# A change to a kernel

A Trainium2 kernel in raw Bass for eight cores. Each change is traced through the code before it is run; then its result is given, and at the end why.

## The inputs

From the reference program:

~~~python
kernel_name = 'mk_macaron_d1_jaxref_4096_70c49c'
~~~

The reference program's inputs, by name, type and shape, before any split over the cores:

~~~text
L0_attn_x: float32 [2, 4096, 4096]
L0_attn_Wq: float32 [4096, 4096]
L0_attn_Wk: float32 [128, 4096]
L0_attn_Wv: float32 [128, 4096]
L0_attn_Wo: float32 [4096, 4096]
L0_ffn_W_base: float32 [4096, 4096]
L0_ffn_b_base: float32 [4096]
L0_ffn_W_router: float32 [8, 4096]
L0_ffn_A: float32 [8, 16, 4096]
L0_ffn_B: float32 [8, 4096, 16]
~~~

## The kernel

This version passes the check below. Parts that the changes do not touch are left out, as marked.

~~~python
import numpy as np
import concourse.bass as bass
import concourse.mybir as mybir
from concourse.bass_utils import run_bass_kernel_spmd
from contextlib import ExitStack
F32 = mybir.dt.float32
BF16 = mybir.dt.bfloat16
AX = mybir.AxisListType
ALU = mybir.AluOpType
ACT = mybir.ActivationFunctionType
D = 4096
NC = 32
# ... lines 13 to 17 left out
SCALE = 1.0 / float(np.sqrt(128.0))
EPS = 1e-5
AW = 56784
def resh(ap, shape):
    names = [chr(97 + i) for i in range(len(shape))]
    return ap.rearrange("p (" + " ".join(names) + ") -> p " + " ".join(names),
                        **{n: s for n, s in zip(names, shape)})
class Region:
    def __init__(self, t, off, words):
        self.t, self.off, self.end = t, off, off + words
    def f32(self, words, shape=None):
        o = self.off
        self.off += words
        assert self.off <= self.end, (self.off, self.end)
        ap = self.t[:, o:o + words]
        return resh(ap, shape) if shape else ap
    def bf16(self, n, shape=None):
        ap = self.f32((n + 1) // 2).bitcast(BF16)
        return resh(ap, shape) if shape else ap
    def sub(self, words):
        o = self.off
        self.off += words
        assert self.off <= self.end, (self.off, self.end)
        return Region(self.t, o, words)
    def again(self):
        return Region(self.t, self.off, self.end - self.off)
# ... lines 44 to 50 stand in the diff
    wo_h = dt("wo", [NC, 128, D])
    wk_h = dt("wk", [128, D])
    wv_h = dt("wv", [128, D])
    wa_h = dt("wa", [128, D])
    wr_h = dt("wr", [128, NC * 8])
# ... lines 56 to 68 left out
    PS = E(nc.psum_tensor("PS", [128, 4096], F32))
    bank = lambda b: PS[:, b * 512:(b + 1) * 512]
    bankh = lambda b: PS[:, b * 512:(b + 1) * 512].bitcast(BF16)
    tk = lambda t: slice(t * 512, (t + 1) * 512)
    root = Region(arena, 0, AW)
    cst = root.sub(1488)
    XCR = [root.sub(8192) for _ in range(3)]
    OR = root.sub(16384)
    WR = [root.sub(2048) for _ in range(3)]
    SGR = root.sub(4096)
    KVR = root.sub(4096)
    xc = [r.again().bf16(NC * 512, (NC, 512)) for r in XCR]
    wring = [r.bf16(NC * 128, (NC, 128)) for r in WR]
    stg_r = SGR.again()
    stg = [stg_r.f32(2048) for _ in range(2)]
    idb = cst.bf16(128)
    onesb = cst.bf16(128)
    onesf = cst.f32(128)
    one1 = cst.f32(1)
    eps1 = cst.f32(1)
    eps4 = cst.f32(1)
    bh = cst.f32(NC)
# ... lines 91 to 93 left out
    eyef = cst.f32(128)
# ... lines 95 to 98 left out
    msk = cst.f32(32, (4, 8))
    m1 = cst.f32(4)
    m2 = cst.f32(4)
    dm = cst.f32(4)
    p1 = cst.f32(4)
# ... lines 104 to 130 stand in the diff
    OT = OR.again().bf16(2 * H * 512, (2, H, 512))
    x1r = XCR[1].again()
    f2 = dict(ar=x1r.bf16(NC * 136, (NC, 136)), bb=x1r.bf16(D),
              xs=[x1r.f32(512) for _ in range(4)], tmp=[x1r.f32(512) for _ in range(2)],
              hw=x1r.bf16(OWN))
    kv2 = KVR.again()
    f2.update(acc1=kv2.f32(1024), acc2=kv2.f32(1024), sqs=[kv2.f32(512) for _ in range(2)],
              rh=kv2.f32(1024))
    FF = {"f1": f1, "wo": f2, "f2": f2}
# ... lines 140 to 152 left out
    x2v = XCR[2].again().f32(8192)
    xbuf = [KVR.again().f32(4096), x2v[:, 0:4096], x2v[:, 4096:8192], SGR.again().f32(4096)]
    up0 = XCR[0].again().f32(8192)
    x2s = [up0[:, 4096 + k * 1024:4096 + (k + 1) * 1024] for k in range(4)]
    x2s += [x2v[:, k * 1024:(k + 1) * 1024] for k in range(8)]
# ... lines 158 to 170 stand in the diff
    C = {n: 0 for n in NAMES}
    def up(name, key, by=1):
        C[name] += by
        T[name, key] = C[name]
        return S[name], by
# ... lines 176 to 182 stand in the diff
    HALF = {key: m for m, key in enumerate(halves)}
    def half_src(key):
        k, hf = key
        cols = slice(hf * 2048, (hf + 1) * 2048)
        if k in ("wa", "wa2"):
# ... lines 188 to 201 left out
    def half_dst(key):
        k, hf = key
# ... lines 204 to 221 left out
    EV = [("f1",) + p for p in order1] + [("wo",) + p for p in ordero] + [("f2",) + p for p in order2]
# ... lines 223 to 232 left out
    for of in range(32):
        tile_last[of] = ("mk", ("f1", of, 2 if of < 29 else 1))
        tile_last[TO + of] = ("mout", ("wo", of, 1))
        tile_last[TF + of] = ("mk", ("f2", of, 1))
    tile_last[TK] = ("mkv", (1, 0))
# ... lines 238 to 248 stand in the diff
    for n in range(48):
        x1_after.append([])
        while nx < 48 and nx - (8 if nx < 36 else 4) <= n:
            x1_after[n].append(nx)
            nx += 1
# ... lines 254 to 286 left out
    def sync(sy):
        sy.dma_start(out=eyef, in_=eye_h).then_inc(*up("cst", 0, 16))
        sy.dma_start(out=bh, in_=bb_h).then_inc(*up("cst", 1, 16))
        sy.dma_start(out=vmf, in_=vm_h).then_inc(*up("cst", 2, 16))
        sy.dma_start(out=a01, in_=a01_h).then_inc(*up("cst", 3, 16))
        sy.dma_start(out=rst, in_=wr_h).then_inc(*up("cst", 4, 16))
        def half(*key):
            m = HALF[key]
# ... lines 295 to 313 stand in the diff
            stage, of, t = EV[n]
            k = n % 4
            if stage == "wo" and n - 96 < 4:
                sy.wait_ge(*at("mq", NU - 1))
            elif n >= 4:
                sy.wait_ge(*at("st%d" % k, n - 4))
                before, before_of, _ = EV[n - 4]
                if before != "f2":
                    sy.wait_ge(*at("sq", n - 4))
                    if before_of < 29:
                        sy.wait_ge(*at("acc", ("a1", n - 4)))
            if stage == "f2":
                m = EN["wo", of, t]
                sy.wait_ge(*at("st%d" % (m % 4), m))
            src = {"f1": xr_h, "wo": x1h, "f2": x2h}[stage]
            sy.dma_start(out=FF[stage]["xs"][k], in_=src[t, of]).then_inc(*up("xs%d" % k, n, 16))
        def x1_load(n):
            t, c = x1_seq[n]
            k = x1_slot[n]
            earlier = [j for j in range(n) if x1_slot[j] == k]
            if earlier:
                sy.wait_ge(*at(c1(earlier[-1]), earlier[-1]))
            for of in (c, c + 1):
                m = EN["f1", of, t]
# ... lines 338 to 374 stand in the diff
        tile(4)
        tile(5)
        n = 13
        for of in range(3, 29):
            if of + 3 < 32:
                tile(of + 3)
            for t in range(3):
                residual(n)
# ... lines 383 to 405 left out
        def table(t, j, earlier):
            sy.wait_ge(*at("mk", ("f1", 31, 1)))
            if earlier is not None:
                sy.wait_ge(*at("tables", (earlier, 1)))
            sy.dma_start(out=csr[2 * j], in_=cos_h[t]).then_inc(*up("cs%d" % j, (t, 0), 16))
            sy.dma_start(out=csr[2 * j + 1], in_=sin_h[t]).then_inc(*up("cs%d" % j, (t, 1), 16))
# ... lines 412 to 426 left out
        def x2_load(n):
            t, c = x2_seq[n]
            k = x2_slot[n]
            if n >= 20:
                sy.wait_ge(*at(c2(n - 8), n - 8))
# ... lines 432 to 452 left out
        for of in range(1, 29):
# ... lines 454 to 501 left out
        for of in range(3, 32):
            if of > 3 and of + 3 < 32:
                tile(TF + of + 3)
            for t in range(2):
                if (of, t) != (3, 0):
                    residual(n)
                    n += 1
            if of == 3:
                tile(TF + 6)
# ... lines 511 to 525 stand in the diff
            f = FF[stage]
            xs = f["xs"][n % 4]
            dst = {"f1": x1h, "wo": x2h, "f2": out_h}[stage]
            q.wait_ge(*at("evac", n))
            q.dma_start(out=dst[t, of], in_=xs).then_inc(*up("st%d" % (n % 4), n, 16))
            if sums:
                a1 = f["acc1"][:, tk(t)]
                a2 = f["acc2"][:, tk(t)]
                if (stage, t) in last_sum:
                    q.wait_ge(*at("acc", ("a2", last_sum[stage, t])))
                q.tensor_tensor(a1, a1, xs, ALU.add).then_inc(*up("acc", ("a1", n)))
# ... lines 537 to 554 stand in the diff
        def center1(first, count):
            for n in range(first, first + count):
                if n % 4 == 3:
                    t, c = x1_seq[n]
                    q.wait_ge(*at("rg%d" % x1_slot[n], n))
                    q.wait_ge(*at("meanback", ("f1", t)))
                    q.wait_ge(*at("mk", ("f1", 31, t)))
                    q.tensor_tensor(xc[t][:, c:c + 2, :], resh(ring4[x1_slot[n]], (2, 512)),
                                    f1["acc1"][:, tk(t)].unsqueeze(1).broadcast_to([128, 2, 512]),
                                    ALU.subtract).then_inc(*up("c1p", n))
# ... lines 565 to 580 left out
        for u in range(NU):
# ... lines 582 to 584 left out
            q.tensor_tensor(qrb[u % 2], rt1[u % 2], rt2[u % 2], ALU.add).then_inc(*up("qadd", u))
        q.wait_ge(*at("acczero", "wo"))
        q.drain()
        store("wo", 0, 0)
        store("wo", 0, 1)
        for of in range(1, 29):
            for t in range(2):
                store("wo", of, t)
        def center2(first, count):
            for n in range(first, first + count):
                if n % 4 == 3:
# ... lines 596 to 604 left out
                    q.tensor_tensor(xc3[t][:, c:c + 2, :], resh(x2s[x2_slot[n]], (2, 512)),
                                    f2["acc1"][:, tk(t)].unsqueeze(1).broadcast_to([128, 2, 512]),
                                    ALU.subtract).then_inc(*up("c2p", n))
# ... lines 608 to 617 left out
        for of, t in order2:
# ... lines 619 to 621 left out
    def scalar(a):
        def cast(*key, parts=1, behind=None):
            m = HALF[key]
            k, hf = key
            if behind is not None:
                a.wait_ge(*behind)
            a.wait_ge(*at("stg%d" % (m % 2), m))
            if not isinstance(k, str) and k >= 3 and hf == 0:
                a.wait_ge(*at(*tile_last[k - 3]))
            src, dst = resh(stg[m % 2], (16, 128)), half_dst(key)
            n = 16 // parts
            for j in range(parts - 1):
                a.activation(dst[:, j * n:(j + 1) * n, :], src[:, j * n:(j + 1) * n, :], ACT.Copy)
            a.activation(dst[:, 16 - n:16, :], src[:, 16 - n:16, :], ACT.Copy).then_inc(*up("cast", m))
# ... lines 636 to 663 stand in the diff
        def sq(stage, of, t):
            n = EN[stage, of, t]
            f = FF[stage]
            a.wait_ge(*at("evac", n))
            if stage == "wo" and n - 96 < 2:
                a.wait_ge(*at("acczero", "wo"))
            elif n >= 2:
                a.wait_ge(*at("acc", ("a2", n - 2)))
            a.activation(f["sqs"][n % 2], f["xs"][n % 4], ACT.Square).then_inc(*up("sq", n))
        def late(stage, of, t):
# ... lines 674 to 676 left out
            a.wait_ge(*at("evac", n))
            ps, po, pt = EV[n - 2]
            if po < 29:
                a.wait_ge(*at("acc", ("a2", n - 2)))
            else:
                a.wait_ge(*at("mstat", (ps, pt, po - 29)))
            a.activation(s[:, 0:512], f["xs"][n % 4], ACT.Copy)
            a.activation(s[:, 512:1024], f["xs"][n % 4], ACT.Square).then_inc(*up("sq", n))
        def stat(stage, t, mb):
            f = FF[stage]
# ... lines 687 to 727 stand in the diff
            for t in range(3):
                sq("f1", of, t)
        tile(31)
        late("f1", 29, 2)
# ... lines 732 to 744 left out
        def rs1(t):
            a2 = f1["acc2"][:, tk(t)]
            a.wait_ge(*at("varback", ("f1", t)))
            a.activation(a2, a2, ACT.Ln, bias=eps1, scale=1.0).then_inc(*up("ln", ("f1", t)))
            a.wait_ge(*at("ln", ("f1", t)))
            a.activation(a2, a2, ACT.Exp, scale=-0.5).then_inc(*up("rs1", t))
# ... lines 751 to 755 left out
        def ocopy(u):
# ... lines 757 to 763 left out
            a.activation(OT[:, u % 2, u // 2, :], bankh(7)[:, 0:512], ACT.Copy).then_inc(*up("ocopy", u))
        def sigmoid(u, k):
# ... lines 766 to 768 left out
            a.activation(sgb[u % 2][:, k * 512:(k + 1) * 512], bank(sc_bank(u, k)), ACT.Sigmoid,
                         scale=SCALE).then_inc(*up("sig", (u, k)))
# ... lines 771 to 783 left out
        for of in range(1, 29):
# ... lines 785 to 809 left out
        def rs2(t):
            rh = f2["rh"][:, tk(t)]
            a.wait_ge(*at("varback", ("wo", t)))
            a.activation(rh, f2["acc2"][:, tk(t)], ACT.Ln, bias=eps4, scale=4.0).then_inc(*up("ln", ("wo", t)))
            a.wait_ge(*at("ln", ("wo", t)))
            a.activation(rh, rh, ACT.Exp, scale=-0.5).then_inc(*up("rs1", ("wo", t)))
# ... lines 816 to 824 left out
        for of in range(3, 30):
            if of > 3:
                tile(TF + of + 2)
            if of == 3:
                tile(TF + 5)
    def vector(v):
        v.memset(onesb, 1.0 / D)
# ... lines 832 to 852 stand in the diff
            v.wait_ge(*at("mlow", (stage, t, 3)))
            v.tensor_copy(ltm, arv[:, :, 128:136])
            v.drain()
            v.reduce_max(m1, ltm, axis=AX.X)
            v.drain()
            v.tensor_tensor(eq1, ltm, b8(m1), ALU.is_equal)
            v.drain()
            v.scalar_tensor_tensor(msk, eq1, -1e30, ltm, ALU.mult, ALU.add)
            v.drain()
# ... lines 862 to 871 stand in the diff
            v.drain()
            v.tensor_tensor(eq1, eq1, eq2, ALU.add)
            v.drain()
            h4 = resh(hwt, (4, 8, 16))
            if (stage, t) != ("f1", 0):
                v.wait_ge(*at("mhwt", (stage, t - 1) if t > 0 else ("f1", 2)))
            for p in range(3):
                v.tensor_tensor(h4[:, p], resh(arv[:, p, 0:128], (8, 16)),
                                eq1[:, p, :].unsqueeze(2).broadcast_to([128, 8, 16]), ALU.mult)
            v.tensor_tensor(h4[:, 3], resh(arv[:, 3, 0:128], (8, 16)),
                            eq1[:, 3, :].unsqueeze(2).broadcast_to([128, 8, 16]),
                            ALU.mult).then_inc(*up("hwt", (stage, t)))
        def evac(stage, of, t):
            key = (stage, of, t)
            n = EN[key]
            f = FF[stage]
            xs = f["xs"][n % 4]
            b = bank(bank_of(key))
            v.wait_ge(*at("mout", key))
# ... lines 891 to 898 stand in the diff
                v.scalar_tensor_tensor(xs, b, bh[:, of:of + 1], xs, ALU.add, ALU.add).then_inc(*up("evac", n))
        def varback(stage, t, sb):
            a2 = FF[stage]["acc2"][:, tk(t)]
# ... lines 902 to 920 stand in the diff
        def center1(first, count):
            for n in range(first, first + count):
                if n % 4 != 3:
                    t, c = x1_seq[n]
                    v.wait_ge(*at("rg%d" % x1_slot[n], n))
                    if n % 16 == 0:
                        v.wait_ge(*at("meanback", ("f1", t)))
                        v.wait_ge(*at("mk", ("f1", 31, t)))
                    v.tensor_tensor(xc[t][:, c:c + 2, :], resh(ring4[x1_slot[n]], (2, 512)),
                                    bank(MB[t][0]).unsqueeze(1).broadcast_to([128, 2, 512]),
                                    ALU.subtract).then_inc(*up("c1v", n))
# ... lines 932 to 948 left out
        def tables(t, j):
            a2 = f1["acc2"][:, tk(t)]
            v.wait_ge(*at("cs%d" % j, (t, 1)))
            v.wait_ge(*at("rs1", t))
            v.tensor_tensor(tab[t][0], csr[2 * j], a2, ALU.mult)
            v.tensor_tensor(tab[t][1], csr[2 * j + 1], a2, ALU.mult).then_inc(*up("tables", (t, 1)))
            v.drain()
# ... lines 956 to 959 left out
        def keys(t):
# ... lines 961 to 964 left out
            rotate(bank(kv_bank[t][0]), tab[t], f1["tmp"][0], f1["tmp"][1]).then_inc(*up("kvhalf", (t, 0)))
            v.drain()
            v.tensor_tensor(krb[:, tk(t)], f1["tmp"][0], f1["tmp"][1], ALU.add).then_inc(*up("krope", t))
        def values(t):
            j = t % 2
            v.wait_ge(*at("mkv", (t, 1)))
            if t == 2:
                v.wait_ge(*at("mstat", ("f1", 1, 2)))
# ... lines 973 to 1008 left out
        def combine(u, p):
# ... lines 1010 to 1031 left out
            v.scalar_tensor_tensor(ob, U[:, 260:388], sm[:, 5:6], r2,
                                   ALU.mult, ALU.add).then_inc(*up("comb", (u, p)))
# ... lines 1034 to 1041 left out
        v.memset(f2["acc2"], 0.0).then_inc(*up("acczero", "wo"))
        for of, t in ordero[:58]:
            evac("wo", of, t)
        def center2(first, count):
            for n in range(first, first + count):
                if n % 4 != 3:
# ... lines 1048 to 1055 left out
                    v.tensor_tensor(xc3[t][:, c:c + 2, :], resh(x2s[x2_slot[n]], (2, 512)),
                                    bank(MB2[t][0]).unsqueeze(1).broadcast_to([128, 2, 512]),
                                    ALU.subtract).then_inc(*up("c2v", n))
# ... lines 1059 to 1074 left out
        for of in range(3):
            evac("f2", of, 0)
        gating("f2", 1)
        for of, t in order2[3:]:
            evac("f2", of, t)
    def tensor(t_):
        pe = t_
        def weights(k, c):
            if c == 0:
# ... lines 1084 to 1105 stand in the diff
                    pe.wait_ge(*at("hwcopy", ("f1", t - 1)))
                if t > 0 and p == 2:
                    pe.wait_ge(*at("hwt", ("f1", t - 1)))
            else:
                if t == 0 and p == 0:
                    pe.wait_ge(*at("cast", HALF[("bs2", 1)]))
                    pe.wait_ge(*at("varback", ("wo", 0)))
                if t == 0 and p == 2:
                    pe.wait_ge(*at("varback", ("wo", 1)))
                if t == 1 and p == 0:
                    pe.wait_ge(*at("hwcopy", ("f2", 0)))
# ... lines 1117 to 1147 stand in the diff
                pe.transpose(bankh(4)[:, p * 128:(p + 1) * 128], hwt[:, p * 128:(p + 1) * 128], idb)
            pe.transpose(bankh(4)[:, 384:512], hwt[:, 384:512], idb).then_inc(*up("mhwt", (stage, t)))
        def products(key, xct, k, between=None, stop=False, last=True):
            w = wring[k % 3]
            b = bank(bank_of(key))
            prior = before_in_bank(key)
            if prior is not None:
                pe.wait_ge(*at("evac", EN[prior]))
            for c in range(NC):
                weights(k, c)
                mm = pe.matmul(b, w[:, c, :], xct[:, c, :], start=(c == 0), stop=(stop and c == NC - 1))
                if c == NC - 1:
                    mm.then_inc(*up("mout" if stop else "mk", key))
                if between is not None:
                    between(c)
        def bias(key):
            stage, of, t = key
            f = FF[stage]
            if of < 3:
                pe.wait_ge(*at("hwcopy", (stage, t)))
            pe.matmul(bank(bank_of(key)), f["bb"][:, of * 128:(of + 1) * 128], f["hw"][:, tk(t)], start=False,
                      stop=True).then_inc(*up("mout", key))
        def stat(stage, t, n, mb, sb):
            f = FF[stage]
            if n == 0:
                last = EN[stage, 28, t]
                pe.wait_ge(*at("acc", ("a2", last)))
                pe.matmul(bank(mb), onesf, f["acc1"][:, tk(t)], start=True, stop=False)
                pe.matmul(bank(sb), onesf, f["acc2"][:, tk(t)], start=True, stop=False)
            m = EN[stage, 29 + n, t]
            s = f["sqs"][m % 2].bitcast(BF16)
            pe.wait_ge(*at("sq", m))
# ... lines 1180 to 1209 stand in the diff
                bias(("f1", of, t))
        def stat1(t, n):
# ... lines 1212 to 1219 stand in the diff
            return between
        def stat11(c):
            if c == 18:
                pe.wait_ge(*at("c1v", 14))
                pe.wait_ge(*at("varback", ("f1", 2)))
                stat("f1", 1, 0, *MB[1])
        def group1(of, t, between=None):
# ... lines 1227 to 1237 left out
        def keyval(t, which, between=None):
# ... lines 1239 to 1241 left out
            if (t, which) == (2, 0):
                pe.wait_ge(*at("evac", EN["f1", 30, 0]))
            if (t, which) == (2, 1):
                pe.wait_ge(*at("evac", EN["f1", 29, 1]))
            if (t, which) == (0, 0):
                pe.wait_ge(*at("evac", EN["f1", 30, 1]))
            if (t, which) == (0, 1):
                pe.wait_ge(*at("evac", EN["f1", 31, 1]))
# ... lines 1250 to 1283 left out
        def queries(u, between=None):
            h, hf = u // 2, u % 2
# ... lines 1286 to 1354 left out
        def first(t, u, between):
# ... lines 1356 to 1362 left out
        def last_head(t):
            pe.wait_ge(*at("ocopy", NU - 2 + t))
            pe.matmul(bank(t), wring[TO % 3][:, 31, :], OT[:, t, 31, :], start=False,
                      stop=True).then_inc(*up("mout", ("wo", 0, t)))
# ... lines 1367 to 1378 left out
        for of in range(1, 29):
# ... lines 1380 to 1399 left out
            return run
        def group2(of, t, between=None):
            products(("f2", of, t), xc3[t], TF + of, between)
        group2(0, 0, centred(0, stat2(1, 2)))
# ... lines 1404 to 1410 stand in the diff
        for of in range(3):
# ... lines 1412 to 1418 stand in the diff
        group2(3, 0)
        bias(("f2", 3, 0))
        for of in range(3):
            bias(("f2", of, 1))
        for of in range(3, 32):
# ... lines 1424 to 1453 left out
def kernel(L0_attn_x, L0_attn_Wq, L0_attn_Wk, L0_attn_Wv, L0_attn_Wo,
           L0_ffn_W_base, L0_ffn_b_base, L0_ffn_W_router, L0_ffn_A, L0_ffn_B):
    x = np.asarray(L0_attn_x, np.float32)
    B, S, _ = x.shape
    f = lambda a: np.asarray(a, np.float32)
    wr = f(L0_ffn_W_router)
    shared = dict(
        wb=_tiles(f(L0_ffn_W_base)),
        wq=_tiles(f(L0_attn_Wq)),
        wo=_tiles(f(L0_attn_Wo)),
        wk=_tiles(f(L0_attn_Wk))[0],
        wv=_tiles(f(L0_attn_Wv))[0],
        wa=_tiles(f(L0_ffn_A).reshape(128, D))[0],
        wr=np.ascontiguousarray(wr.reshape(8, NC, 128).transpose(2, 1, 0)).reshape(128, NC * 8),
        bs=np.ascontiguousarray(np.transpose(f(L0_ffn_B), (0, 2, 1)).reshape(128, D)),
# ... lines 1469 to 1474 left out
    for c in range(8):
# ... lines 1476 to 1482 left out
        xs = xe[perm]
# ... lines 1484 to 1492 left out
        for qch in range(8):
            a1[:, qch] = lin[np.arange(128) + (qch % 2) * 128]
        a0 = (np.float32(1.0) - a1).astype(np.float32)
        if qc == 0:
            a0[:, 0:2] = 0.0
# ... lines 1498 to 1504 stand in the diff
            a01=np.ascontiguousarray(np.stack([a0, a1], axis=2).reshape(128, 16)),
            vm=np.ascontiguousarray(np.broadcast_to(valid, (128, NKC))))
        in_maps.append(m)
    res = run_bass_kernel_spmd(nc, in_maps, core_ids=list(range(8)))
# ... lines 1509 to 1516 left out
~~~

## The check

Each version is built for the chip and then run in the instruction-level simulator with its race detector on. The run must end, and the outputs must be finite and agree with the reference within bounds. A version can fail by a data race, a semaphore race, a deadlock, NaN or inf, wrong values, a read of memory that it has not written, or a refusal by the build. The simulator fills memory that was never written with NaN and refuses most reads of bytes that still belong to an earlier tile.

## Change 1, to the kernel above

~~~diff
--- before.py
+++ after.py
@@ -44,7 +44,7 @@
 def program(T):
     nc = bass.Bass("TRN2", target_bir_lowering=False, dynamic_dma_scratch_size=2048)
     dt = lambda n, s, d=F32, k="ExternalInput": nc.dram_tensor(n, s, d, kind=k).ap()
-    xp_h = dt("xp", [12, 128, NC * 128])
+    xp_h = dt("xp", [12, 128, D])
     xr_h = dt("xr", [3, NC, 128, 512])
     wb_h = dt("wb", [NC, 128, D])
     wq_h = dt("wq", [NC, 128, D])
@@ -104,27 +104,27 @@
     p2 = cst.f32(4)
     rcol = cst.f32(4)
     hwt = cst.bf16(512)
-    msb = [cst.f32(128) for _ in range(2)]
+    stats = [cst.f32(48, (8, 6)) for _ in range(2)]
+    meanvar = [cst.f32(2) for _ in range(2)]
+    rstd = [cst.f32(1) for _ in range(2)]
     o1 = OR.again()
     ring_r = o1.sub(4736)
     ring4 = [ring_r.again().f32(4096)[:, k * 1024:(k + 1) * 1024] for k in range(4)]
     ring4 += [KVR.again().f32(4096)[:, k * 1024:(k + 1) * 1024] for k in range(4)]
     f_ar = ring_r.bf16(NC * 136, (NC, 136))
-    f_sq = ring_r.bf16(NC * 128, (NC, 128))
-    f_hs = ring_r.f32(512)
+    xnt = [ring_r.bf16(D)]
     f1 = dict(ar=f_ar, acc1=o1.f32(1536), acc2=o1.f32(1536))
     bbr = o1.sub(2048)
     f1["bb"] = bbr.again().bf16(D)
     csr = [bbr.f32(512) for _ in range(4)]
     hwr = o1.sub(768)
     f1["hw"] = hwr.bf16(EXT)
-    rhr = o1.sub(1536)
-    f1["rh"] = rhr.again().f32(1536)
-    tabh = [rhr.f32(512) for _ in range(2)]
+    tpr = o1.sub(2048)
+    xnt.append(tpr.again().bf16(D))
+    tabh = [tpr.f32(512) for _ in range(2)]
+    f1["tmp"] = [tpr.f32(512) for _ in range(2)]
     xsr = o1.sub(2048)
     f1["xs"] = [xsr.f32(512) for _ in range(4)]
-    tmr = o1.sub(1024)
-    f1["tmp"] = [tmr.f32(512) for _ in range(2)]
     sqr = o1.sub(1024)
     f1["sqs"] = [sqr.again().f32(1024)[:, k * 512:(k + 1) * 512] for k in range(2)]
     vTb = [sqr.bf16(512) for _ in range(2)]
@@ -158,13 +158,13 @@
     upo = OR.again().f32(8192)
     x2s += [upo[:, k * 1024:(k + 1) * 1024] for k in range(8)]
     xc3 = [xc[0], xc[2]]
-    NAMES = ["cst", "setup", "idb", "router", "cast", "mean", "square", "sqrt", "pcopy", "hwcopy", "acczero",
-             "center", "rstd", "dmul", "gate", "hwt", "evac", "hsum", "acc",
-             "mmean", "mlow", "mvar", "mrcol", "mhwt", "mk", "mout", "mstat",
+    NAMES = ["cst", "setup", "cast", "rcopy", "pcopy", "hwcopy", "acczero",
+             "moments", "rhalf", "rstd", "normed", "turned", "mturn", "dmul", "hwt", "evac", "acc",
+             "mlow", "mrcol", "mhwt", "mk", "mout", "mstat",
              "sq", "meanback", "varback", "ln", "rs1", "tables", "kvhalf", "krope", "vmul", "vdone",
              "mkv", "mvt", "c1v", "c1p", "mq", "rope", "qadd", "msc", "sig", "mav", "comb", "mtr", "ocopy",
              "c2v", "c2p"]
-    NAMES += ["stg%d" % k for k in range(2)] + ["xp%d" % k for k in range(4)]
+    NAMES += ["stg%d" % k for k in range(2)] + ["xa%d" % k for k in range(4)] + ["xb%d" % k for k in range(4)]
     NAMES += ["xs%d" % k for k in range(4)] + ["st%d" % k for k in range(4)]
     NAMES += ["rg%d" % k for k in range(8)] + ["ry%d" % k for k in range(20)] + ["cs%d" % k for k in range(2)]
     S = {n: E(nc.semaphore("s_" + n)) for n in NAMES}
@@ -176,7 +176,7 @@
     def at(name, key):
         return S[name], T.get((name, key), 1)
     TK, TV, TQ, TO, TF = 32, 33, 34, 66, 98
-    halves = [("wa", 0), ("wa", 1)] + [(k, hf) for k in range(3) for hf in range(2)] + [("bs", 0), ("bs", 1)]
+    halves = [(0, 0), (0, 1), (1, 0), (1, 1), ("wa", 0), ("wa", 1), (2, 0), (2, 1), ("bs", 0), ("bs", 1)]
     halves += [(k, hf) for k in range(3, TO + 7) for hf in range(2)] + [("wa2", 0), ("wa2", 1)]
     halves += [(TO + 7, 0), (TO + 7, 1), ("bs2", 0), ("bs2", 1)]
     halves += [(k, hf) for k in range(TO + 8, TF + 32) for hf in range(2)]
@@ -238,11 +238,7 @@
     tile_last[TV] = ("mkv", (1, 1))
     for h in range(H):
         tile_last[TQ + h] = ("mq", 2 * h + 1)
-    xslot = [i % 3 if i < 8 else (0, 3)[i % 2] for i in range(12)]
-    xp_after = {0: 3, 1: 4, 2: 5, 3: 6, 4: 7, 5: 9, 6: 8, 8: 10, 9: 11}
-    b6_seq = [("mean", i) for i in range(5)] + [("rc", 0)] + [("mean", i) for i in range(5, 9)]
-    b6_seq += [("rc", 1)] + [("mean", i) for i in range(9, 12)] + [("rc", 2), ("rc", 3), ("rc", 4)]
-    b6_before = dict(zip(b6_seq[1:], b6_seq))
+    xslot = [0, 1, 2, 0, 1, 2, 0, 1, 2, 0, 3, 0]
     x1_seq = [(t, c) for t in (2, 0, 1) for c in range(0, NC, 2)]
     x1_slot = [n % 8 if n < 32 else n % 4 for n in range(48)]
     x1_after, nx = [], 8
@@ -295,19 +291,20 @@
             if m >= 2:
                 sy.wait_ge(*at("cast", m - 2))
             if m in (10, 11):
-                sy.wait_ge(*at("center", 11))
+                sy.wait_ge(*at("normed", 10))
             sy.dma_start(out=stg[m % 2], in_=half_src(key)).then_inc(*up("stg%d" % (m % 2), m, 16))
         def tile(k):
             half(k, 0)
             half(k, 1)
         def piece(i):
             k = xslot[i]
-            if i == 9:
+            if i == 10:
                 sy.wait_ge(*at("cast", HALF[("bs", 1)]))
             earlier = [j for j in range(i) if xslot[j] == k]
             if earlier:
-                sy.wait_ge(*at("center", earlier[-1]))
-            sy.dma_start(out=xbuf[k], in_=xp_h[i]).then_inc(*up("xp%d" % k, i, 16))
+                sy.wait_ge(*at("normed", earlier[-1]))
+            sy.dma_start(out=xbuf[k][:, 0:2048], in_=xp_h[i][:, 0:2048]).then_inc(*up("xa%d" % k, i, 16))
+            sy.dma_start(out=xbuf[k][:, 2048:4096], in_=xp_h[i][:, 2048:4096]).then_inc(*up("xb%d" % k, i, 16))
         def residual(n):
             if n >= len(EV):
                 return
@@ -338,37 +335,31 @@
                 sy.wait_ge(*at("st%d" % (m % 4), m))
             if n < 8:
                 sy.wait_ge(*at("hwcopy", ("f1", 2)))
-                sy.wait_ge(*at("mvar", 11))
-                sy.wait_ge(*at("mmean", 11))
-                sy.wait_ge(*at("center", 10))
+                sy.wait_ge(*at("mturn", (10, 3)))
+                sy.wait_ge(*at("normed", 11))
             sy.dma_start(out=resh(ring4[k], (2, 512)), in_=x1h[t, c:c + 2].rearrange("c p n -> p c n")
                          ).then_inc(*up("rg%d" % k, n, 16))
         def x1_loads_behind(first, count):
             for n in range(first, first + count):
                 for m in x1_after[n]:
                     x1_load(m)
-        piece(0)
+        for i in range(4):
+            piece(i)
+        tile(0)
+        tile(1)
         half("wa", 0)
         half("wa", 1)
-        piece(1)
-        piece(2)
-        tile(0)
-        piece(3)
-        tile(1)
-        piece(4)
         tile(2)
-        piece(5)
+        for i in range(4, 8):
+            piece(i)
         half("bs", 0)
         half("bs", 1)
-        piece(6)
         for n in range(4):
             residual(n)
-        for i in (4, 5, 6):
-            piece(xp_after[i])
-        for n in range(4, 7):
-            residual(n)
-        for i in (8, 9):
-            piece(xp_after[i])
+        for i in range(8, 12):
+            piece(i)
+            if i > 8:
+                residual(i - 5)
         for n in range(7, 13):
             residual(n)
         tile(3)
@@ -511,15 +502,6 @@
     def gpsimd(q):
         q.wait_ge(*at("acczero", "f1"))
         q.drain()
-        def hsum(i):
-            x = xbuf[xslot[i]]
-            q.wait_ge(*at("xp%d" % xslot[i], i))
-            if i > 0:
-                q.wait_ge(*at("mmean", i - 1))
-            q.tensor_tensor(f_hs, x[:, 0:512], x[:, 512:1024], ALU.add).then_inc(*up("hsum", (i, 1)))
-            for k in range(2, 8):
-                q.wait_ge(*at("hsum", (i, k - 1)))
-                q.tensor_tensor(f_hs, f_hs, x[:, k * 512:(k + 1) * 512], ALU.add).then_inc(*up("hsum", (i, k)))
         last_sum = {}
         def store(stage, of, t, sums=True):
             n = EN[stage, of, t]
@@ -537,18 +519,21 @@
                 q.wait_ge(*at("sq", n))
                 q.tensor_tensor(a2, a2, f["sqs"][n % 2], ALU.add).then_inc(*up("acc", ("a2", n)))
                 last_sum[stage, t] = n
-        for i in range(5):
-            hsum(i)
-        for i in (5, 6, 7):
-            hsum(i)
+        def rstds(first):
+            for i in range(first, first + 4):
+                j = i % 2
+                q.wait_ge(*at("moments", i))
+                q.tensor_scalar(rstd[j], meanvar[j][:, 1:2], EPS, -0.5, ALU.add, ALU.pow).then_inc(*up("rhalf", i))
+                q.wait_ge(*at("rhalf", i))
+                q.tensor_scalar(rstd[j], rstd[j], 0.5, None, ALU.mult).then_inc(*up("rstd", i))
+        rstds(0)
+        rstds(4)
         for of in range(3):
             store("f1", of, 0)
-        for i in (8, 9, 10, 11):
-            hsum(i)
-        for of in range(3):
-            store("f1", of, 1)
-        for of in range(3):
-            store("f1", of, 2)
+        rstds(8)
+        for t in (1, 2):
+            for of in range(3):
+                store("f1", of, t)
         for of in range(3, 29):
             for t in range(3):
                 store("f1", of, t)
@@ -636,28 +621,21 @@
         def tile(k, parts=1):
             cast(k, 0, parts=parts)
             cast(k, 1, parts=parts)
-        def mean(i):
-            a.wait_ge(*at("mmean", i))
-            if i >= 2:
-                a.wait_ge(*at("center", i - 2))
-            a.activation(msb[i % 2], bank(6)[:, 0:128], ACT.Copy).then_inc(*up("mean", ("mean", i)))
-        def square(i):
+        def turned(i):
             t, p = i // 4, i % 4
-            a.wait_ge(*at("center", i))
-            if i > 0:
-                a.wait_ge(*at("mvar", i - 1))
-            a.activation(f_sq, xc[t][:, :, p * 128:(p + 1) * 128], ACT.Square).then_inc(*up("square", i))
+            for g in range(4):
+                a.wait_ge(*at("mturn", (i, g)))
+                a.activation(xc[t][:, 8 * g:8 * g + 8, p * 128:(p + 1) * 128],
+                             resh(bankh(6 + g % 2)[:, 0:1024], (8, 128)), ACT.Copy).then_inc(*up("turned", (i, g)))
         def gate(stage, t):
-            key = ("rc", t if stage == "f1" else 3 + t)
-            a.wait_ge(*at("mrcol", (stage, t)))
-            if key != ("rc", 0):
-                a.wait_ge(*at("hwt", b6_last_gate(stage, t)))
-            a.activation(rcol, bank(6)[:, 0:4], ACT.Copy).then_inc(*up("mean", key))
+            if stage == "f2":
+                a.wait_ge(*at("mrcol", t))
+                if t > 0:
+                    a.wait_ge(*at("hwt", (stage, t - 1)))
+                a.activation(rcol, bank(6)[:, 0:4], ACT.Copy).then_inc(*up("rcopy", t))
             a.wait_ge(*at("dmul", (stage, t)))
             a.activation(p1, dm, ACT.Sigmoid, scale=2.0)
             a.activation(p2, dm, ACT.Sigmoid, scale=-2.0).then_inc(*up("pcopy", (stage, t)))
-        def b6_last_gate(stage, t):
-            return (stage, t - 1) if t > 0 else ("f1", 2)
         def hwcopy(stage, t):
             a.wait_ge(*at("mhwt", (stage, t)))
             a.activation(FF[stage]["hw"][:, tk(t)], bankh(4)[:, 0:512], ACT.Copy).then_inc(*up("hwcopy", (stage, t)))
@@ -687,41 +665,36 @@
             a.wait_ge(*at("mstat", (stage, t, 2)))
             a.activation(f["acc1"][:, tk(t)], bank(mb), ACT.Copy)
             a.activation(f["acc2"][:, tk(t)], bank(mb), ACT.Square).then_inc(*up("meanback", (stage, t)))
+        for i in range(3):
+            turned(i)
+        cast(0, 0)
+        turned(3)
+        cast(0, 1)
+        tile(1)
         a.wait_ge(*at("cst", 4))
         a.activation(f1["ar"][:, :, 128:136], resh(rst, (NC, 8)), ACT.Copy)
         cast("wa", 0)
         cast("wa", 1)
-        tile(0)
-        mean(0)
-        for i in range(4):
-            mean(i + 1)
-            square(i)
-            if i == 0:
-                tile(1)
-            if i == 1:
-                tile(2)
-            if i == 2:
-                cast("bs", 0)
-                cast("bs", 1)
-        for t in range(3):
-            a.wait_ge(*at("mvar", 4 * t + 3))
-            if t == 0:
-                a.wait_ge(*at("setup", 0))
-            a.activation(f1["rh"][:, tk(t)], bank(7), ACT.Sqrt, bias=eps4, scale=4.0).then_inc(*up("sqrt", t))
-            gate("f1", t)
-            hwcopy("f1", t)
-            if t < 2:
-                for i in range(4 * t + 4, 4 * t + 7):
-                    mean(i + 1)
-                    square(i)
-            for of in range(3):
-                sq("f1", of, t)
-            if t < 2:
-                i = 4 * t + 7
-                if t == 0:
-                    mean(i + 1)
-                square(i)
+        tile(2)
+        gate("f1", 0)
+        hwcopy("f1", 0)
+        for i in range(4, 8):
+            turned(i)
+        cast("bs", 0)
+        cast("bs", 1)
+        for of in range(3):
+            sq("f1", of, 0)
+        gate("f1", 1)
+        hwcopy("f1", 1)
+        for of in range(3):
+            turned(8 + of)
+            sq("f1", of, 1)
+        turned(11)
         tile(3)
+        gate("f1", 2)
+        hwcopy("f1", 2)
+        for of in range(3):
+            sq("f1", of, 2)
         tile(4)
         for of in range(3, 29):
             tile(of + 2)
@@ -832,21 +805,30 @@
         v.memset(onesf, 1.0 / D)
         v.memset(one1, 1.0)
         v.memset(eps1, EPS)
-        v.memset(eps4, 4.0 * EPS).then_inc(*up("setup", 0))
+        v.memset(eps4, 4.0 * EPS)
         v.wait_ge(*at("cst", 4))
-        v.tensor_copy(idb, eyef)
+        v.tensor_copy(idb, eyef).then_inc(*up("setup", 1))
         v.tensor_copy(vmb, vmf)
         v.drain()
         v.tensor_scalar(bh, bh, 0.5, None, ALU.mult)
         v.memset(f1["acc1"], 0.0)
         v.memset(f1["acc2"], 0.0).then_inc(*up("acczero", "f1"))
-        def center(i):
-            t, p = i // 4, i % 4
-            v.wait_ge(*at("mean", ("mean", i)))
-            v.wait_ge(*at("xp%d" % xslot[i], i))
-            v.tensor_tensor(xc[t][:, :, p * 128:(p + 1) * 128], resh(xbuf[xslot[i]], (NC, 128)),
-                            msb[i % 2].unsqueeze(1).broadcast_to([128, NC, 128]),
-                            ALU.subtract).then_inc(*up("center", i))
+        def normalise(i):
+            j, k = i % 2, xslot[i]
+            x = xbuf[k]
+            for g in range(8):
+                if g == 0:
+                    v.wait_ge(*at("xa%d" % k, i))
+                if g == 4:
+                    v.wait_ge(*at("xb%d" % k, i))
+                v.bn_stats(stats[j][:, g, :], x[:, g * 512:(g + 1) * 512])
+            v.drain()
+            v.bn_aggr(meanvar[j], stats[j]).then_inc(*up("moments", i))
+            v.wait_ge(*at("rstd", i))
+            if i >= 2:
+                v.wait_ge(*at("mturn", (i - 2, 3)))
+            v.tensor_scalar(xnt[j], x, meanvar[j][:, 0:1], rstd[j], ALU.subtract,
+                            ALU.mult).then_inc(*up("normed", i))
         arv = resh(PS[:, 4 * 512:6 * 512], (4, 256))
         b8 = lambda x: x.unsqueeze(2).broadcast_to([128, 4, 8])
         def gating(stage, t):
@@ -862,10 +844,13 @@
             v.reduce_max(m2, msk, axis=AX.X)
             v.drain()
             v.tensor_tensor(eq2, msk, b8(m2), ALU.is_equal)
-            v.tensor_tensor(dm, m1, m2, ALU.subtract)
-            v.drain()
-            v.wait_ge(*at("mean", ("rc", t if stage == "f1" else 3 + t)))
-            v.tensor_tensor(dm, dm, rcol, ALU.mult).then_inc(*up("dmul", (stage, t)))
+            if stage == "f1":
+                v.tensor_tensor(dm, m1, m2, ALU.subtract).then_inc(*up("dmul", (stage, t)))
+            else:
+                v.tensor_tensor(dm, m1, m2, ALU.subtract)
+                v.drain()
+                v.wait_ge(*at("rcopy", t))
+                v.tensor_tensor(dm, dm, rcol, ALU.mult).then_inc(*up("dmul", (stage, t)))
             v.wait_ge(*at("pcopy", (stage, t)))
             v.scalar_tensor_tensor(eq1, eq1, 2.0, b8(p1), ALU.mult, ALU.mult)
             v.scalar_tensor_tensor(eq2, eq2, 2.0, b8(p2), ALU.mult, ALU.mult)
@@ -891,8 +876,10 @@
             v.wait_ge(*at("xs%d" % (n % 4), n))
             if stage == "wo":
                 v.tensor_tensor(xs, b, xs, ALU.add).then_inc(*up("evac", n))
+            elif stage == "f1":
+                v.scalar_tensor_tensor(xs, b, bh[:, of:of + 1], xs, ALU.add, ALU.add).then_inc(*up("evac", n))
             else:
-                if stage == "f2" and of == 0:
+                if of == 0:
                     v.wait_ge(*at("rs1", ("wo", t)))
                 v.tensor_tensor(b, b, f["rh"][:, tk(t)], ALU.mult)
                 v.drain()
@@ -902,19 +889,20 @@
             v.wait_ge(*at("meanback", (stage, t)))
             v.tensor_tensor(a2, bank(sb), a2, ALU.subtract).then_inc(*up("varback", (stage, t)))
         for i in range(4):
-            center(i)
-        for t in range(3):
-            rh = f1["rh"][:, tk(t)]
-            v.wait_ge(*at("sqrt", t))
-            v.reciprocal(rh, rh).then_inc(*up("rstd", t))
-            gating("f1", t)
-            if t < 2:
-                for i in range(4 * t + 4, 4 * t + 7):
-                    center(i)
-            for of in range(3):
-                evac("f1", of, t)
-            if t < 2:
-                center(4 * t + 7)
+            normalise(i)
+        gating("f1", 0)
+        for i in range(4, 8):
+            normalise(i)
+        for of in range(3):
+            evac("f1", of, 0)
+        normalise(8)
+        gating("f1", 1)
+        for of in range(3):
+            normalise(9 + of)
+            evac("f1", of, 1)
+        gating("f1", 2)
+        for of in range(3):
+            evac("f1", of, 2)
         for of in range(3, 29):
             for t in range(3):
                 evac("f1", of, t)
@@ -1084,22 +1072,28 @@
                 pe.wait_ge(*at("cast", HALF[(k, 0)]))
             if c == 16:
                 pe.wait_ge(*at("cast", HALF[(k, 1)]))
-        def mean(i):
-            pe.wait_ge(*at("hsum", (i, 7)))
+        def turn(i):
+            x = xnt[i % 2]
             if i == 0:
-                pe.wait_ge(*at("setup", 0))
-            else:
-                pe.wait_ge(*at("mean", b6_before[("mean", i)]))
-            for k in range(3):
-                pe.matmul(bank(6)[:, 0:128], onesf, f_hs[:, k * 128:(k + 1) * 128], start=(k == 0), stop=False)
-            pe.matmul(bank(6)[:, 0:128], onesf, f_hs[:, 384:512], start=False, stop=True).then_inc(*up("mmean", i))
+                pe.wait_ge(*at("setup", 1))
+            pe.wait_ge(*at("normed", i))
+            for g in range(4):
+                b = bankh(6 + g % 2)
+                if g >= 2:
+                    pe.wait_ge(*at("turned", (i, g - 2)))
+                elif i > 0:
+                    pe.wait_ge(*at("turned", (i - 1, g + 2)))
+                for c in range(7):
+                    pe.transpose(b[:, c * 128:(c + 1) * 128], x[:, (8 * g + c) * 128:(8 * g + c + 1) * 128], idb)
+                pe.transpose(b[:, 896:1024], x[:, (8 * g + 7) * 128:(8 * g + 8) * 128],
+                             idb).then_inc(*up("mturn", (i, g)))
         def lowrank(stage, xct, t, p):
             b, o = 4 + p // 2, (p % 2) * 256
             dst = bank(b)[:, o:o + 136]
             ar = FF[stage]["ar"]
             cols = slice(p * 128, (p + 1) * 128)
             if stage == "f1":
-                pe.wait_ge(*at("center", 4 * t + p))
+                pe.wait_ge(*at("turned", (4 * t + p, 3)))
                 if t == 0 and p == 0:
                     pe.wait_ge(*at("cast", HALF[("wa", 1)]))
                 if t > 0 and p == 0:
@@ -1117,31 +1111,15 @@
             for c in range(NC - 1):
                 pe.matmul(dst, xct[:, c, cols], ar[:, c, :], start=(c == 0), stop=False)
             pe.matmul(dst, xct[:, 31, cols], ar[:, 31, :], start=False, stop=True).then_inc(*up("mlow", (stage, t, p)))
-        def variance(i):
-            t, p = i // 4, i % 4
-            dst = bank(7)[:, p * 128:(p + 1) * 128]
-            pe.wait_ge(*at("square", i))
-            if p == 0 and t > 0:
-                pe.wait_ge(*at("sqrt", t - 1))
-            for c in range(NC - 1):
-                pe.matmul(dst, onesb, f_sq[:, c, :], start=(c == 0), stop=False)
-            pe.matmul(dst, onesb, f_sq[:, 31, :], start=False, stop=True).then_inc(*up("mvar", i))
-        def work(i):
-            lowrank("f1", xc[i // 4], i // 4, i % 4)
-            variance(i)
-        def rcolumn(stage, t):
-            rh = FF[stage]["rh"][:, tk(t)]
-            if stage == "f1":
-                pe.wait_ge(*at("rstd", t))
-                pe.wait_ge(*at("mean", b6_before[("rc", t)]))
-            else:
-                pe.wait_ge(*at("rs1", ("wo", t)))
-                if t == 1:
-                    pe.wait_ge(*at("mean", ("rc", 3)))
+        def rcolumn(t):
+            rh = f2["rh"][:, tk(t)]
+            pe.wait_ge(*at("rs1", ("wo", t)))
+            if t == 1:
+                pe.wait_ge(*at("rcopy", 0))
             for p in range(3):
                 pe.matmul(bank(6)[:, p:p + 1], rh[0:1, p * 128:(p + 1) * 128], one1[0:1, 0:1], start=True, stop=True)
             pe.matmul(bank(6)[:, 3:4], rh[0:1, 384:512], one1[0:1, 0:1], start=True,
-                      stop=True).then_inc(*up("mrcol", (stage, t)))
+                      stop=True).then_inc(*up("mrcol", t))
         def gtrans(stage, t):
             pe.wait_ge(*at("hwt", (stage, t)))
             for p in range(3):
@@ -1180,30 +1158,39 @@
             pe.matmul(bank(mb), onesb, s[:, 0:512], start=False, stop=(n == 2))
             pe.matmul(bank(sb), onesb, s[:, 512:1024], start=False,
                       stop=(n == 2)).then_inc(*up("mstat", (stage, t, n)))
-        mean(0)
+        def lowranks(t):
+            for p in range(4):
+                lowrank("f1", xc[t], t, p)
         for i in range(4):
-            mean(i + 1)
-            work(i)
-        for t in range(3):
-            rcolumn("f1", t)
-            gtrans("f1", t)
-            for of in range(3):
-                if of == 0:
-                    pe.wait_ge(*at("center", 4 * t + 3))
-                    if t == 0:
-                        pe.wait_ge(*at("cast", HALF[("bs", 1)]))
-                products(("f1", of, t), xc[t], of)
-                if t < 2:
-                    i = 4 * t + 4 + of
-                    mean(i + 1)
-                    work(i)
-            for of in range(3):
-                bias(("f1", of, t))
-            if t < 2:
-                i = 4 * t + 7
-                if t == 0:
-                    mean(i + 1)
-                work(i)
+            turn(i)
+        pe.wait_ge(*at("turned", (3, 3)))
+        products(("f1", 0, 0), xc[0], 0)
+        products(("f1", 1, 0), xc[0], 1)
+        lowranks(0)
+        products(("f1", 2, 0), xc[0], 2)
+        gtrans("f1", 0)
+        for i in range(4, 8):
+            turn(i)
+        lowranks(1)
+        pe.wait_ge(*at("cast", HALF[("bs", 1)]))
+        for of in range(3):
+            bias(("f1", of, 0))
+        products(("f1", 0, 1), xc[1], 0)
+        gtrans("f1", 1)
+        bias(("f1", 0, 1))
+        turn(8)
+        for of in (1, 2):
+            products(("f1", of, 1), xc[1], of)
+            bias(("f1", of, 1))
+            turn(8 + of)
+        turn(11)
+        lowranks(2)
+        products(("f1", 0, 2), xc[2], 0)
+        gtrans("f1", 2)
+        bias(("f1", 0, 2))
+        for of in (1, 2):
+            products(("f1", of, 2), xc[2], of)
+            bias(("f1", of, 2))
         for of in range(3, 29):
             for t in range(3):
                 products(("f1", of, t), xc[t], of)
@@ -1212,8 +1199,7 @@
             def between(c):
                 if c == 18:
                     if n == 0 and t == 2:
-                        pe.wait_ge(*at("mean", ("rc", 2)))
-                        pe.wait_ge(*at("sqrt", 2))
+                        pe.wait_ge(*at("turned", (11, 3)))
                         pe.wait_ge(*at("hwcopy", ("f1", 2)))
                         pe.wait_ge(*at("hwt", ("f1", 2)))
                     stat("f1", t, n, *MB[t])
@@ -1404,7 +1390,7 @@
         for p in range(4):
             lowrank("f2", xc3[0], 0, p)
         group2(1, 0)
-        rcolumn("f2", 0)
+        rcolumn(0)
         group2(2, 0)
         gtrans("f2", 0)
         group2(0, 1, centred(1))
@@ -1412,7 +1398,7 @@
             bias(("f2", of, 0))
         for p in range(4):
             lowrank("f2", xc3[1], 1, p)
-        rcolumn("f2", 1)
+        rcolumn(1)
         group2(1, 1)
         group2(2, 1)
         gtrans("f2", 1)
@@ -1498,7 +1484,7 @@
             a1[:, 0:2] = 1.0
         m = dict(shared)
         m.update(
-            xp=np.ascontiguousarray(xs.reshape(12, 128, NC, 128).transpose(0, 3, 2, 1)).reshape(12, 128, NC * 128),
+            xp=np.ascontiguousarray(xs.reshape(12, 128, D)),
             xr=np.ascontiguousarray(xs.reshape(3, 512, NC, 128).transpose(0, 2, 3, 1)),
             cosx=np.ascontiguousarray(cos.T.reshape(128, 3, 512).transpose(1, 0, 2)),
             sinx=np.ascontiguousarray(s2.reshape(128, 3, 512).transpose(1, 0, 2)),
~~~

### Trace

1. The hunks, in order.
   - `xp_h` becomes `[12,128,D]`, and the host writes tokens on partitions.
   - `msb`, `f_sq`, `f_hs`, `f1["rh"]` go. `stats`, `meanvar`, `rstd` (cst) and `xnt` (one in `ring_r`, one in `tpr`) come, and `tmp` moves into `tpr`.
   - `NAMES` loses mean/square/center and gains moments/rhalf/rstd/normed/turned/mturn/rcopy, `xa*`, `xb*`.
   - `halves` and `xslot` are reordered; `xp_after` and `b6_seq` go.
   - Sync: `half`, `piece`, `x1_load` gates and the opening order.
   - GpSimd: `hsum` becomes `rstds`.
   - Scalar: `turned`, a new `gate`, and a new opening order.
   - Vector: `normalise` replaces `center`; f1 `evac` loses the `rh` multiply; new opening order.
   - PE: `turn` into banks 6/7, `rcolumn` for f2 only, new opening order, new gate in `stat1`.
   - Host: the xp layout.

2. Space. cst loses 256 words and gains 96+4+2. `ring_r` holds 2176+2048 = 4224 of 4736. `o1` sums to 4736+3072+2048+768+2048+2048+1024 = 15744 of 16384. `tpr` is 2048 words: either one `xnt` or four 512-word tiles. All fit.

3. Arithmetic. Each partition is now a token, so `bn_stats` over eight 512-element runs and `bn_aggr` give mean and variance per token. GpSimd forms `(var+EPS)^-0.5` and then halves it. The old factor was 1/sqrt(4·var+4·EPS), the same half. `xc` is therefore already scaled, so f1 gating drops `rcol` and `evac` drops `rh`. This is consistent. Both pointer scalars of `normalise` are fp32, so they share a dtype, as the Trainium skill requires when there are two. GpSimd touches only SBUF. The skill does not say whether `ALU.pow` runs there; a small doubt remains.

4. Are `stats`, `meanvar`, `rstd` overwritten early? Trip i=2 reuses j=0. `bn_stats` i=2 comes after vector waited `rstd` 0, hence after `moments` 0. `bn_aggr` i=2 follows a `v.drain()`, so `normed` 0 has finished reading `meanvar[0]` and `rstd[0]`. GpSimd rewrites `rstd[0]` only after `moments` 2. Closed. `xnt[0]` at i=2 waits `mturn (0,3)`. Closed.

5. x buffers. Slots are 0,1,2,0,1,2,0,1,2,0,3,0. Slot 0 sits in KVR, slots 1 and 2 in XCR[2], slot 3 in SGR. Does `turned(8)` overwrite XCR[2] while it is read? It waits `mturn (8,0)`, which follows `normed` 8, the last read of slot 2; slot 1 ended at `normed` 7. Closed. Slot 3 overlaps `stg`: piece 10 waits the cast of `("bs",1)`, and m=10,11 wait `normed` 10. Closed. The x1 ring waits `mturn (10,3)`, the last read of `xnt[0]`, and `normed` 11, the last read of KVR.

6. PSUM banks 6 and 7. `turn` g=0,1 waits `turned(i-1,2)` and `turned(i-1,3)`; g=2,3 waits `turned(i,0)` and `turned(i,1)`. Each write is behind the scalar read of that bank. Eight bf16 transposes of 128 fill 1024 halves, exactly 2 KiB. The later `stat1` waits `turned (11,3)`. Closed.

7. The first trips across engines. Sync issues pieces 0-2, then piece 3 after `normed` 0. Vector, GpSimd and PE run i=0..3. Scalar runs `turned` 0-2, `cast(0,0)`, `turned(3)`; tile 0 is issued after piece 3, which needs only `normed` 0. Halves m=0..9 are cast in issue order. `gtrans("f1",0)` needs `hwt`, from `gating`, which needs `pcopy` from `gate`; tile 2 and the wa casts before it were issued ahead of piece 4. This advances.

8. The middle trips. Does `normalise(8)` wait in a ring? It needs `rstd` 8, behind GpSimd's stores n=0..2, which need `sq` 0..2, which need `evac` 0..2, which vector runs before it. Their `mout` needs the bias after `lowranks(1)`, all reachable. GpSimd then holds stores for t=1 until `moments` 11. `sq` 3 and 4 need `acc` a2 of n=1 and 2, already done; `sq` 5 needs n=3, which follows `rstd` 11. Vector reaches `normalise(11)` after `evac` 4, whose xs comes from `residual(4)` after piece 9. `mturn (9,3)` needs `turned(9)` after `sq` 3, which is available. `turned(11)` follows `sq` 5. This advances too.

9. The end of the opening on scalar. The new order is `turned(11)`, `tile(3)`, `gate("f1", 2)`, `hwcopy("f1", 2)`, then `sq("f1", of, 2)` for three `of`. The old order had the three t=2 squares before `tile(3)`. `tile(3)` starts with `cast(3,0)`, m=10, which waits `at("stg%d" % (m % 2), m)`: stg0 at its sixth load, 96.

10. Who issues load m=10? Only sync, at its own `tile(3)`, which follows `for n in range(7, 13): residual(n)`. What do those residuals wait on? For n≥4 each waits `st` of n-4 and, for stage f1, `at("sq", n - 4)` and, with `of` of n-4 below 29, `at("acc", ("a1", n - 4))`. `residual(7)`, `(8)`, `(9)` need n=3, 4, 5, the t=1 tiles, which complete by step 8. `residual(10)` needs st2 and `sq` of n=6, the seventh square.

11. Is n=6 a t=2 tile? The list `order1` is left out. However `sq` is a counter raised only by scalar, and before `tile(3)` exactly six squares are issued: three for t=0 and three for t=1. Values 7, 8 and 9 come from t=2. Evac and store order show the same t-major first nine. Since `residual(10..12)` wait on entries 6, 7, 8, these t=2 tiles are what they need.

12. Can the store wait alone be met? `st` of n=6 needs `evac` (f1,0,2), which vector issues after `gating("f1", 2)`, which waits `pcopy ("f1",2)` from `gate("f1", 2)`, also behind scalar's `tile(3)`. So all the waits of `residual(10)` are blocked by the same scalar instruction.

13. The ring is: sync at `residual(10)` waits for scalar's t=2 work; scalar at `cast(3,0)` waits for the load that sync issues after `residual(12)`. Stage buffer depth does not help, since the load has not been issued. No timing avoids it.

14. Remaining places. f2's `rcolumn`/`rcopy` pair is renamed on both sides: PE t=1 waits `rcopy` 0, vector waits `rcopy` t. `setup` now has one increment after all the memsets PE needs. Nothing there fails before step 13.

15. Weighing: the operands look legal apart from the unconfirmed `pow`, and no earlier race was found. The ring between sync's `residual(10)` and scalar's moved squares behind `tile(3)` is certain on every schedule. The forecast is a hang.

Verdict before the run: it deadlocks (chance of passing: 4 in 100).

### Result

The version was refused by the build.

~~~text
AssertionError: tensor_scalar on nc.gpsimd: op0=add and op1=pow must each be one of bypass, add, subtract, mult, max, min, is_equal, is_gt, is_ge, is_le, is_lt, the Pool engine's TENSOR_SCALAR op set (neuron-cc: NCC_IXCG966 "Instruction engine check failed (Pool)"; a bit-vector op pair is a Vector-engine-only form there, NCC_IBIR766). not_equal and the bit-vector ops run on nc.vector.tensor_scalar; divide, pow, mod and abs_max on neither engine's tensor_scalar
  line 1423, in build: program(T)[1].close()
  line 1416, in program: block.gpsimd(gpsimd)
  line 529, in gpsimd: rstds(0)
  line 526, in rstds: q.tensor_scalar(rstd[j], meanvar[j][:, 1:2], EPS, -0.5, ALU.add, ALU.pow).then_inc(*up("rhalf", i))
~~~

## Trying a fix

The build stops at `rstds(0)`, line 529: its first `q.tensor_scalar` pairs `ALU.add` with `ALU.pow`. The message admits no `pow` in Pool's set and none on the Vector engine's `tensor_scalar` either, so a move there does not help. That added line is the fault. A repair must supply 1/sqrt(4·var+4·EPS) by legal operations: `Sqrt` on the scalar engine with `eps4`, then the vector `reciprocal`, as the earlier version did. Each root must stand in scalar's queue before any work that waits for its `normed`; root 8 must precede `gate("f1", 1)`. The ring of steps 9 to 13 would follow: `residual(10)` needs a square behind `cast(3, 0)`, whose load comes after `residual(12)`. Scalar's `tile(3)` therefore goes behind the t=2 squares.

~~~diff
--- before.py
+++ after.py
@@ -520,16 +520,6 @@
                 q.tensor_tensor(a2, a2, f["sqs"][n % 2], ALU.add).then_inc(*up("acc", ("a2", n)))
                 last_sum[stage, t] = n
-        def rstds(first):
-            for i in range(first, first + 4):
-                j = i % 2
-                q.wait_ge(*at("moments", i))
-                q.tensor_scalar(rstd[j], meanvar[j][:, 1:2], EPS, -0.5, ALU.add, ALU.pow).then_inc(*up("rhalf", i))
-                q.wait_ge(*at("rhalf", i))
-                q.tensor_scalar(rstd[j], rstd[j], 0.5, None, ALU.mult).then_inc(*up("rstd", i))
-        rstds(0)
-        rstds(4)
         for of in range(3):
             store("f1", of, 0)
-        rstds(8)
         for t in (1, 2):
             for of in range(3):
@@ -622,4 +612,8 @@
             cast(k, 0, parts=parts)
             cast(k, 1, parts=parts)
+        def root(i):
+            a.wait_ge(*at("moments", i))
+            a.activation(rstd[i % 2], meanvar[i % 2][:, 1:2], ACT.Sqrt, bias=eps4,
+                         scale=4.0).then_inc(*up("rhalf", i))
         def turned(i):
             t, p = i // 4, i % 4
@@ -666,5 +660,7 @@
             a.activation(f["acc1"][:, tk(t)], bank(mb), ACT.Copy)
             a.activation(f["acc2"][:, tk(t)], bank(mb), ACT.Square).then_inc(*up("meanback", (stage, t)))
+        root(0)
         for i in range(3):
+            root(i + 1)
             turned(i)
         cast(0, 0)
@@ -679,5 +675,8 @@
         gate("f1", 0)
         hwcopy("f1", 0)
+        root(4)
         for i in range(4, 8):
+            if i < 7:
+                root(i + 1)
             turned(i)
         cast("bs", 0)
@@ -685,15 +684,17 @@
         for of in range(3):
             sq("f1", of, 0)
+        root(8)
         gate("f1", 1)
         hwcopy("f1", 1)
         for of in range(3):
+            root(9 + of)
             turned(8 + of)
             sq("f1", of, 1)
         turned(11)
-        tile(3)
         gate("f1", 2)
         hwcopy("f1", 2)
         for of in range(3):
             sq("f1", of, 2)
+        tile(3)
         tile(4)
         for of in range(3, 29):
@@ -825,4 +826,6 @@
             v.drain()
             v.bn_aggr(meanvar[j], stats[j]).then_inc(*up("moments", i))
+            v.wait_ge(*at("rhalf", i))
+            v.reciprocal(rstd[j], rstd[j]).then_inc(*up("rstd", i))
             v.wait_ge(*at("rstd", i))
             if i >= 2:
~~~

Every root waits only for `moments` of its own piece, and the work in front of that piece is already queued: root 4 follows `gate("f1", 0)`, root 8 precedes `gate("f1", 1)`, roots 9 to 11 precede the squares of their turns. The drain before `bn_aggr` covers reuse of `rstd[j]`. No space is added. The new risk is a missed ring among four engines, or a fault in vector or tensor code that the early refusal kept from being built. The balance favours a pass. Chance of passing: 77 in 100.

The patched version passed the check.

The run confirms that the build accepts the new root and that the whole order ends with values in bounds, though not on a chip. The patch cures the refusal. It gives up GpSimd's share: Scalar takes the root and Vector waits for it and inverts it. Moving `tile(3)` was not tested alone; the try states that ring as certain, yet it rests on the left-out `order1` being t-major.

## Why change 1 failed

The rule that decides the case comes from the message: a Pool `tensor_scalar` takes only ops of its listed set. The builder applies it while it traces the engine's code, so no order of events matters. Before the change the rule was not met here, because `ACT.Sqrt` and `v.reciprocal` made the factor.

The ring beside it has a rule of its own: an engine runs its queue in order, so a wait must not stand ahead of the work that its own release needs.

On a chip. The build refuses this version, so no program exists and nothing reaches a chip.

The trace in hindsight. Step 3 went wrong. It met the line and kept "a small doubt" about `ALU.pow`; step 15 then called the operands legal "apart from the unconfirmed `pow`" and ranked a hang first. A build refusal comes before any run, so a new op on a new engine had to be weighed ahead of the ring. The removed lines gave a warning, since the kernel had taken this root without `pow`. Step 1 has a slip without effect: it lists `rstd` among the names that `NAMES` gains, but the old `NAMES` already held it.

The ring of steps 9 to 13 was not run. It follows from the printed waits if the left-out `order1` begins t-major: `residual(10)` needs square 6, which Scalar issues behind `tile(3)`, while sync loads that tile after `residual(12)`. The patched version does not have it, because Scalar's `tile(3)` stands behind the t=2 squares again. The ring was therefore probably a real second fault, but the build never let it show.

To carry over. When a change moves a computation to GpSimd `tensor_scalar`, check each ALU op against that engine's allowed set before tracing any waits; `pow` is in neither GpSimd's nor Vector's set for this instruction, by the message.
